# A change to a kernel

A Trainium2 kernel in Tile for eight cores. Each change is traced through the code before it is run; then its result is given, and at the end why.

## The inputs

From the reference program:

~~~python
kernel_name = 'mk_prb_d1_jaxref_r4_476f96'
~~~

The reference program's inputs, by name, type and shape, before any split over the cores:

~~~text
L0_attn_u: bfloat16 [1, 2048, 512]
L0_attn_in_proj_w: bfloat16 [2320, 512]
L0_attn_conv_w: bfloat16 [1280, 4]
L0_attn_conv_b: bfloat16 [1280]
L0_attn_dt_bias: bfloat16 [16]
L0_attn_A_log: bfloat16 [16]
L0_attn_D_skip: bfloat16 [16]
L0_attn_norm_w: bfloat16 [1024]
L0_attn_out_proj_w: bfloat16 [512, 1024]
L0_ffn_w_gate_router: bfloat16 [8, 512]
L0_ffn_w_gate_proj: bfloat16 [8, 192, 512]
L0_ffn_w_up_proj: bfloat16 [8, 192, 512]
L0_ffn_w_down_proj: bfloat16 [8, 512, 192]
~~~

## The kernel

This version passes the check below. Lines that stand in the diff are not repeated here, as marked.

~~~python
# ... lines 1 to 4 stand in the diff
from concourse.libnrt import (
    PhysicalAddress,
    get_dma_mask_from_physical,
    logical_to_physical_core_id,
)
bf16 = mybir.dt.bfloat16
f32 = mybir.dt.float32
u32 = mybir.dt.uint32
ET = mybir.EngineType
AF = mybir.ActivationFunctionType
OP = mybir.AluOpType
GROUPS = [list(range(8))]
PSUM = bass.MemoryType.PSUM
def input_shard_spec():
    return {}
def phys_of(arm, r):
    lg = arm.logical - arm.logical % 8 + r
# ... lines 22 to 109 stand in the diff
        WDB = sb.tile([128, 8, 512], bf16, name="WDB")
        SP.dma_start_transpose(out=WDB[:].rearrange("p e d -> p (e d)")[:, None, :], in_=wd_f[:, 64:192])
        WO = sb.tile([128, 8, 512], bf16, name="WO")
# ... lines 113 to 136 stand in the diff
        xc = sb.tile([128, 4, 259], bf16, name="xc")
        sq = sb.tile([128, 4, 259], bf16, name="sq")
        for k in range(4):
            V.tensor_tensor(out=xc[:, k, :], in0=xT[:, k, 13:272], in1=mean_ps[:, 0:259], op=OP.subtract)
            S.activation(out=sq[:, k, :], in_=xc[:, k, :], func=AF.Square)
        var_ps = ps.tile([128, 512], f32, tag="mm", name="var_ps")
        for k in range(4):
            T.matmul(var_ps[:, 0:259], lhsT=o512, rhs=sq[:, k, :], start=k == 0, stop=k == 3)
        rstd = sb.tile([128, 259], f32, name="rstd")
        S.activation(out=rstd[:], in_=var_ps[:, 0:259], func=AF.Ln, bias=epsc[:, 0:1])
        S.activation(out=rstd[:], in_=rstd[:], func=AF.Exp, scale=-0.5)
        V.tensor_scalar(out=rstd[:, 0:3], in0=rstd[:, 0:3], scalar1=flag[:, 0:1], scalar2=None, op0=OP.mult)
        xn = sb.tile([128, 4, 259], bf16, name="xn")
        for k in range(4):
# ... lines 151 to 212 stand in the diff
        for tt in range(2):
            T.transpose(btp[:, tt * 128 : tt * 128 + 128], BC[:, 0, tt * 128 : tt * 128 + 128], ident)
        V.tensor_copy(out=Btok[:].rearrange("p t n -> p (t n)"), in_=btp[:])
        cbp = pst.tile([128, 512], f32, tag="t", name="cbp")
# ... lines 217 to 350 stand in the diff
            cc.wait_inc(cc.sems[0], inc, acquire=[rcv[:]])
# ... lines 352 to 417 stand in the diff
~~~

## The check

Each version is built for the chip and then run in the instruction-level simulator with its race detector on. The run must end, and the outputs must be finite and agree with the reference within bounds. A version can fail by a data race, a semaphore race, a deadlock, NaN or inf, wrong values, a read of memory that it has not written, or a refusal by the build. The simulator fills memory that was never written with NaN and refuses most reads of bytes that still belong to an earlier tile. Tile gives a tile its slot at its first write; tiles of one tag take their slots in the order in which the code first writes them, while other ready work may be reordered; a deadlock over slots is found when the kernel is built.

## Change 1, to the kernel above

~~~diff
--- before.py
+++ after.py
@@ -1,4 +1,3 @@
-from contextlib import ExitStack
 import ml_dtypes
 import numpy as np
 from concourse import bass, mybir
@@ -22,88 +21,76 @@
     return logical_to_physical_core_id(lg, arm.node_id_4, trn_type="TRN2")
 def consts():
     i = np.arange(128)
-    cb = np.zeros((128, 4, 128), np.float32)
-    cb[:, 0] = np.eye(128)
-    cb[:, 1] = 1.0 / 512
-    cb[:, 2] = i[:, None] <= i[None, :]
-    cb[:, 3] = i[:, None] > i[None, :]
-    cf = np.zeros((128, 2 * 128 + 8), np.float32)
-    cf[:, 0:128] = i[:, None] <= i[None, :]
-    cf[:, 128:256] = 1.0
-    cf[:, 256:264] = np.arange(8)
-    sel = np.zeros((8, 12, 128), np.float32)
-    for j in range(12):
-        for p in range(128):
-            sel[(128 * j + p) // 192, j, p] = 1.0
+    cb = np.zeros((128, 648), np.float32)
+    cb[:, 0:128] = np.eye(128)
+    cb[:, 128:256] = 1.0 / 512
+    cb[:, 256:384] = i[:, None] <= i[None, :]
+    cb[:, 384:512] = 1.0
+    cb[:, 512:640] = np.where(i[:, None] > i[None, :], -1e30, 0.0)
+    cb[:, 640:648] = np.arange(8)
     flag = np.ones((8, 128), np.float32)
     flag[0] = 0.0
-    b = ml_dtypes.bfloat16
-    return cb.astype(b), cf, sel.astype(b), flag
+    return cb.astype(ml_dtypes.bfloat16), flag
 def kernel(tc, ins, outs):
     nc = tc.nc
     V, S, G, T, SP = nc.vector, nc.scalar, nc.gpsimd, nc.tensor, nc.sync
     x = ins["L0_attn_u"][0]
     win = ins["L0_attn_in_proj_w"]
     out = outs[0][0]
-    cbn, cfn, seln, flagn = consts()
+    cbn, flagn = consts()
     cb_d = nc.inline_tensor(cbn, name="cb_d")
-    cf_d = nc.inline_tensor(cfn, name="cf_d")
-    sel_d = nc.inline_tensor(seln, name="sel_d")
     flag_d = nc.inline_tensor(flagn, name="flag_d")
     with (
         tc.sbuf_pool(name="sb", bufs=1) as sb,
         tc.sbuf_pool(name="wk", bufs=3) as wk,
-        ExitStack() as early_stack,
-        ExitStack() as late_stack,
+        tc.tile_pool(name="dram", bufs=1, space=bass.MemoryType.DRAM) as dr,
         tc.tile_pool(name="ps", bufs=4, space=PSUM) as ps,
         tc.tile_pool(name="pst", bufs=2, space=PSUM) as pst,
         tc.tile_pool(name="acc", bufs=2, space=PSUM) as accp,
+        tc.manual_schedule(engines={ET.Activation}),
     ):
-        ea = early_stack.enter_context(tc.sbuf_pool(name="ea", bufs=1))
+        S.preload_act_table_set("natural_log_exp_and_others")
         pid = SP.partition_id()
+        cb = sb.tile([128, 648], bf16, name="cb")
+        S.dma_start(out=cb[:], in_=cb_d[:])
+        ident, o512, tri, ones, neg = (cb[:, i * 128 : i * 128 + 128] for i in range(5))
+        iota8 = cb[:, 640:648]
+        cw = sb.tile([128, 10, 4], bf16, name="cw")
+        S.dma_start(out=cw[:], in_=ins["L0_attn_conv_w"].rearrange("(m p) k -> p m k", p=128))
         xT = sb.tile([128, 4, 272], bf16, name="xT")
         SP.dma_start_transpose(out=xT[:, :, 16:272], in_=x[bass.ds(pid * 256, 256), :])
         SP.dma_start_transpose(out=xT[:, :, 0:16], in_=x[bass.ds(((pid + 7) % 8) * 256 + 240, 16), :])
         flag = sb.tile([128, 1], f32, name="flag")
         SP.dma_start(out=flag[:], in_=flag_d[bass.ds(pid, 1), :].rearrange("a p -> p a"))
-        cb = sb.tile([128, 4, 128], bf16, name="cb")
-        S.dma_start(out=cb[:], in_=cb_d[:])
-        ident, o512, tri, upp = cb[:, 0, :], cb[:, 1, :], cb[:, 2, :], cb[:, 3, :]
-        cf = sb.tile([128, 264], f32, name="cf")
-        S.dma_start(out=cf[:], in_=cf_d[:])
-        triF, onesF, iota8 = cf[:, 0:128], cf[:, 128:256], cf[:, 256:264]
-        cw = sb.tile([128, 10, 4], bf16, name="cw")
-        S.dma_start(out=cw[:], in_=ins["L0_attn_conv_w"].rearrange("(m p) k -> p m k", p=128))
         bcl = sb.tile([128, 3, 16], bf16, name="bcl")
-        for i, n in enumerate(["L0_attn_dt_bias", "L0_attn_A_log", "L0_attn_D_skip"]):
+        for i, n in enumerate(["L0_attn_dt_bias", "L0_attn_A_log"]):
             G.dma_start(out=bcl[:, i, :], in_=ins[n][None, :].to_broadcast([128, 16]))
-        cbias = sb.tile([128, 2], bf16, name="cbias")
-        with nc.allow_non_contiguous_dma(reason="small"):
-            G.dma_start(out=cbias[:], in_=ins["L0_attn_conv_b"][1024:1280].rearrange("(m p) -> p m", p=128))
-        cbrow = sb.tile([1, 1024], bf16, name="cbrow")
-        G.dma_start(out=cbrow[:], in_=ins["L0_attn_conv_b"][None, 0:1024])
+        wr = sb.tile([8, 512], bf16, name="wr")
+        G.dma_start(out=wr[:], in_=ins["L0_ffn_w_gate_router"][:])
+        cbias = sb.tile([128, 10], bf16, name="cbias")
+        Dcol = sb.tile([128, 8], bf16, name="Dcol")
         nw = sb.tile([128, 8], bf16, name="nw")
         with nc.allow_non_contiguous_dma(reason="small"):
+            G.dma_start(out=cbias[:], in_=ins["L0_attn_conv_b"].rearrange("(m p) -> p m", p=128))
+            for i in range(2):
+                G.dma_start(out=Dcol[64 * i : 64 * i + 64, :],
+                            in_=ins["L0_attn_D_skip"].rearrange("(m t) -> t m", t=2)[i : i + 1, :].to_broadcast([64, 8]))
             G.dma_start(out=nw[:], in_=ins["L0_attn_norm_w"].rearrange("(m p) -> p m", p=128))
-        wr = sb.tile([8, 512], bf16, name="wr")
-        G.dma_start(out=wr[:], in_=ins["L0_ffn_w_gate_router"][:])
-        sel = sb.tile([8, 12, 128], bf16, name="sel")
-        G.dma_start(out=sel[:], in_=sel_d[:])
-        xres = sb.tile([128, 2, 512], bf16, name="xres")
-        def wT(name, src, r0, r1, sb=sb):
+        def wT(name, src, r0, r1):
             t = sb.tile([128, 4, r1 - r0], bf16, name=name)
             SP.dma_start_transpose(out=t[:], in_=src[r0:r1, :])
             return t
         W1 = wT("W1", win, 2048, 2320)
-        WX = [wT(f"WX{i}", win, 1024 + 512 * i, 1536 + 512 * i, ea) for i in range(2)]
-        WZ = [wT(f"WZ{i}", win, 512 * i, 512 * i + 512, ea) for i in range(2)]
-        SP.dma_start(out=xres[:], in_=x[bass.ds(pid * 256, 256), :].rearrange("(t p) d -> p t d", p=128))
+        WX = [wT(f"WX{i}", win, 1024 + 512 * i, 1536 + 512 * i) for i in range(2)]
+        WZ = wT("WZ", win, 0, 1024)
+        xres = sb.tile([128, 2, 512], bf16, name="xres")
         wg_f = ins["L0_ffn_w_gate_proj"].rearrange("e f d -> (e f) d")
         wu_f = ins["L0_ffn_w_up_proj"].rearrange("e f d -> (e f) d")
         WG, WU = [], []
-        for i in range(4):
-            WG.append(wT(f"WG{i}", wg_f, 384 * i, 384 * i + 384))
-            WU.append(wT(f"WU{i}", wu_f, 384 * i, 384 * i + 384))
+        for i in range(2):
+            WG.append(wT(f"WG{i}", wg_f, 768 * i, 768 * i + 768))
+            WU.append(wT(f"WU{i}", wu_f, 768 * i, 768 * i + 768))
+        SP.dma_start(out=xres[:], in_=x[bass.ds(pid * 256, 256), :].rearrange("(t p) d -> p t d", p=128))
         wd_f = ins["L0_ffn_w_down_proj"].rearrange("e d f -> (e d) f")
         WDA = sb.tile([128, 8, 512], bf16, name="WDA")
         SP.dma_start_transpose(out=WDA[:].rearrange("p e d -> p (e d)")[:, None, :], in_=wd_f[:, 0:128])
@@ -113,24 +100,20 @@
         SP.dma_start_transpose(out=WO[:], in_=ins["L0_attn_out_proj_w"][:])
         cwf = sb.tile([128, 10, 4], f32, name="cwf")
         V.tensor_copy(out=cwf[:], in_=cw[:])
-        bcf = sb.tile([128, 3, 16], f32, name="bcf")
-        V.tensor_copy(out=bcf[:], in_=bcl[:])
-        onesb = sb.tile([1, 128], bf16, name="onesb")
-        V.memset(onesb[:], 1.0)
-        dg = ea.tile([128, 10, 4, 128], bf16, name="dg")
-        for m in [8, 9]:
-            for k in range(4):
-                V.tensor_scalar(out=dg[:, m, k, :], in0=ident, scalar1=cwf[:, m, k : k + 1], scalar2=None, op0=OP.mult)
-        for m in range(8):
-            for k in range(4):
-                G.tensor_scalar(out=dg[:, m, k, :], in0=ident, scalar1=cwf[:, m, k : k + 1], scalar2=1.0, op0=OP.mult, op1=OP.mult)
-        DI = ea.tile([128, 16, 128], bf16, name="DI")
-        for h in range(16):
-            G.tensor_scalar(out=DI[:, h, :], in0=ident, scalar1=bcf[:, 2, h : h + 1], scalar2=1.0, op0=OP.mult, op1=OP.mult)
         epsc = sb.tile([128, 1], f32, name="epsc")
         V.memset(epsc[:], 1e-5)
         mhalf = sb.tile([128, 1], f32, name="mhalf")
         V.memset(mhalf[:], -0.5)
+        dg = sb.tile([128, 10, 4, 128], bf16, name="dg")
+        def mkdg(m, eng):
+            for k in range(4):
+                c = cwf[:, m, k : k + 1]
+                if eng is S:
+                    S.activation(out=dg[:, m, k, :], in_=ident, func=AF.Copy, scale=c)
+                else:
+                    eng.tensor_scalar(out=dg[:, m, k, :], in0=ident, scalar1=c, scalar2=1.0, op0=OP.mult, op1=OP.mult)
+        for m, e in ((8, V), (9, S), (0, V), (1, S)):
+            mkdg(m, e)
         mean_ps = ps.tile([128, 512], f32, tag="mm", name="mean_ps")
         for k in range(4):
             T.matmul(mean_ps[:, 0:259], lhsT=o512, rhs=xT[:, k, 13:272], start=k == 0, stop=k == 3)
@@ -151,62 +134,134 @@
             V.tensor_tensor(out=xn[:, k, :], in0=xc[:, k, :], in1=rstd[:], op=OP.mult)
         def tok(tt, k):
             return xn[:, k, 3 + tt * 128 : 131 + tt * 128]
+        bcf = sb.tile([128, 2, 16], f32, name="bcf")
+        V.tensor_copy(out=bcf[:], in_=bcl[:, 0:2, :])
+        eA = sb.tile([128, 16], f32, name="eA")
+        S.activation(out=eA[:], in_=bcf[:, 1, :], func=AF.Exp)
         dps = pst.tile([128, 512], f32, tag="t", name="dps")
         for tt in range(2):
             for k in range(4):
                 T.matmul(dps[:, tt * 16 : tt * 16 + 16], lhsT=tok(tt, k), rhs=W1[:, k, 256:272], start=k == 0, stop=k == 3)
-        dv = sb.tile([128, 6, 2, 16], f32, name="dv")
-        u_, a_, dt_, dA, cs_, w2 = (dv[:, i] for i in range(6))
-        V.tensor_tensor(out=u_, in0=dps[:, 0:32].rearrange("p (t h) -> p t h", t=2), in1=bcf[:, 0:1, :].to_broadcast([128, 2, 16]), op=OP.add)
-        V.tensor_scalar(out=a_, in0=u_, scalar1=-1.0, scalar2=None, op0=OP.mult)
-        V.tensor_tensor(out=a_, in0=u_, in1=a_, op=OP.max)
+        dv = sb.tile([128, 10, 32], f32, name="dv")
+        u_, a_, dt_, dl_, cs_, bs_, w2_, w2p, r2, dec_ = (dv[:, i, :] for i in range(10))
+        def th(a):
+            return a.rearrange("p (t h) -> p t h", t=2)
+        V.tensor_tensor(out=th(u_), in0=th(dps[:, 0:32]), in1=bcf[:, 0:1, :].to_broadcast([128, 2, 16]), op=OP.add)
+        V.scalar_tensor_tensor(out=a_, in0=u_, scalar=-1.0, in1=u_, op0=OP.mult, op1=OP.max)
         S.activation(out=a_, in_=a_, func=AF.Exp, scale=-1.0)
         S.activation(out=a_, in_=a_, func=AF.Ln, bias=1.0)
         V.scalar_tensor_tensor(out=dt_, in0=u_, scalar=0.0, in1=a_, op0=OP.max, op1=OP.add)
-        eA = sb.tile([128, 16], f32, name="eA")
-        S.activation(out=eA[:], in_=bcf[:, 1, :], func=AF.Exp)
-        for tt in range(2):
-            V.scalar_tensor_tensor(out=dA[:, tt, :], in0=dt_[:, tt, :], scalar=-1.0, in1=eA[:], op0=OP.mult, op1=OP.mult)
+        dAb = sb.tile([128, 32], bf16, name="dAb")
+        V.scalar_tensor_tensor(out=th(dAb[:]), in0=th(dt_), scalar=-1.0, in1=eA[:].unsqueeze(1).to_broadcast([128, 2, 16]), op0=OP.mult, op1=OP.mult)
+        V.tensor_scalar(out=dl_, in0=dt_, scalar1=1e-30, scalar2=None, op0=OP.max)
+        S.activation(out=dl_, in_=dl_, func=AF.Ln)
         cps = pst.tile([128, 512], f32, tag="t", name="cps")
-        dA2 = dA.rearrange("p t h -> p (t h)")
-        T.matmul(cps[:, 0:32], lhsT=triF, rhs=dA2, start=True, stop=True)
-        T.matmul(cps[:, 32:64], lhsT=onesF, rhs=dA2, start=True, stop=True)
-        cs2 = cs_.rearrange("p t h -> p (t h)")
-        V.tensor_copy(out=cs2, in_=cps[:, 0:32])
-        ex = sb.tile([128, 4, 2, 16], f32, name="ex")
-        e_, dec_, Dt = ex[:, 0], ex[:, 1], ex[:, 2]
-        S.activation(out=e_.rearrange("p t h -> p (t h)"), in_=cps[:, 0:32], func=AF.Exp)
-        S.activation(out=Dt.rearrange("p t h -> p (t h)"), in_=cps[:, 32:64], func=AF.Exp)
-        V.tensor_tensor(out=cs2, in0=cps[:, 32:64], in1=cs2, op=OP.subtract)
-        S.activation(out=dec_.rearrange("p t h -> p (t h)"), in_=cs2, func=AF.Exp)
-        V.tensor_tensor(out=w2, in0=dt_, in1=dec_, op=OP.mult)
-        E = [ea.tile([128, 16, 128], bf16, name=f"E{i}") for i in range(2)]
-        for tt in range(2):
-            for q in range(4):
-                sps = ps.tile([128, 512], f32, tag="mm", name="sps")
-                for i in range(4):
-                    h = 4 * q + i
-                    dU = wk.tile([128, 128], bf16, name="dU", bufs=6)
-                    V.tensor_scalar(out=dU[:], in0=upp, scalar1=dA[:, tt, h : h + 1], scalar2=None, op0=OP.mult)
-                    T.matmul(sps[:, i * 128 : i * 128 + 128], lhsT=dU[:], rhs=tri, start=True, stop=True)
-                S.activation(out=E[tt][:, 4 * q : 4 * q + 4, :].rearrange("p h l -> p (h l)"), in_=sps[:], func=AF.Exp)
-        raw = ea.tile([128, 10, 259], bf16, name="raw")
+        T.matmul(cps[:, 0:32], lhsT=tri, rhs=dAb[:], start=True, stop=True)
+        T.matmul(cps[:, 32:64], lhsT=ones, rhs=dAb[:], start=True, stop=True)
+        V.tensor_tensor(out=bs_, in0=dl_, in1=cps[:, 0:32], op=OP.subtract)
+        V.tensor_copy(out=cs_, in_=cps[:, 0:32])
+        V.tensor_tensor(out=r2, in0=cps[:, 32:64], in1=cs_, op=OP.subtract)
+        eb = sb.tile([128, 32], bf16, name="eb")
+        S.activation(out=eb[:], in_=cps[:, 0:32], func=AF.Exp)
+        Dt = sb.tile([128, 2, 16], f32, name="Dt")
+        S.activation(out=Dt[:].rearrange("p t h -> p (t h)"), in_=cps[:, 32:64], func=AF.Exp)
+        S.activation(out=dec_, in_=r2, func=AF.Exp)
+        V.tensor_tensor(out=w2_, in0=dt_, in1=dec_, op=OP.mult)
+        V.tensor_tensor(out=w2p[:, 0:16], in0=w2_[:, 0:16], in1=Dt[:, 1, :], op=OP.mult)
+        V.tensor_copy(out=w2p[:, 16:32], in_=w2_[:, 16:32])
+        etp = pst.tile([16, 256], bf16, tag="t", name="etp")
+        for tt in range(2):
+            T.transpose(etp[:, tt * 128 : tt * 128 + 128], eb[:, tt * 16 : tt * 16 + 16], ident)
+        eT = sb.tile([16, 256], bf16, name="eT")
+        V.tensor_copy(out=eT[:], in_=etp[:])
+        e_d = dr.tile([16, 256], bf16, name="e_d")
+        G.dma_start(out=e_d[:], in_=eT[:])
+        Ce = sb.tile([128, 16, 256], bf16, name="Ce")
+        G.dma_start(out=Ce[:], in_=e_d[:].unsqueeze(0).to_broadcast([128, 16, 256]))
+        WrT = sb.tile([128, 4, 9], bf16, name="WrT")
+        wrp = pst.tile([128, 4, 8], bf16, tag="t", name="wrp")
+        for k in range(4):
+            T.transpose(wrp[:, k, :], wr[:, k * 128 : k * 128 + 128], ident[0:8, 0:8])
+        V.tensor_copy(out=WrT[:, :, 0:8], in_=wrp[:])
+        V.memset(WrT[:, :, 8:9], 1.0 / 512)
+        rps = pst.tile([128, 512], f32, tag="t", name="rps")
+        for k in range(4):
+            T.matmul(rps[:, 0:8], lhsT=o512, rhs=WrT[:, k, 0:8], start=k == 0, stop=k == 3)
+        for tt in range(2):
+            c0 = 8 + tt * 10
+            for k in range(4):
+                T.matmul(rps[:, c0 : c0 + 9], lhsT=xT[:, k, 16 + tt * 128 : 144 + tt * 128], rhs=WrT[:, k, :], start=k == 0, stop=k == 3)
+            for k in range(4):
+                T.matmul(rps[:, c0 + 9 : c0 + 10], lhsT=sq[:, k, 3 + tt * 128 : 131 + tt * 128], rhs=o512[:, 0:1], start=k == 0, stop=k == 3)
+        rs = sb.tile([128, 64], f32, name="rs")
+        V.tensor_copy(out=rs[:, 0:28], in_=rps[:, 0:28])
+        rr = rs[:, 8:28].rearrange("p (t c) -> p t c", t=2)
+        rt = sb.tile([128, 2, 64], f32, name="rt")
+        ix = sb.tile([128, 2, 8], u32, name="ix")
+        S.activation(out=rt[:, :, 41:42], in_=rr[:, :, 9:10], func=AF.Ln, bias=epsc[:, 0:1])
+        S.activation(out=rt[:, :, 41:42], in_=rt[:, :, 41:42], func=AF.Exp, scale=-0.5)
+        V.tensor_scalar(out=rt[:, :, 40:41], in0=rr[:, :, 8:9], scalar1=-512.0, scalar2=None, op0=OP.mult)
+        for tt in range(2):
+            V.scalar_tensor_tensor(out=rt[:, tt, 0:8], in0=rs[:, 0:8], scalar=rt[:, tt, 40:41], in1=rr[:, tt, 0:8], op0=OP.mult, op1=OP.add)
+            V.max(out=rt[:, tt, 8:16], in_=rt[:, tt, 0:8])
+            V.max_index(out=ix[:, tt, :], in_max=rt[:, tt, 8:16], in_values=rt[:, tt, 0:8])
+        V.tensor_copy(out=rt[:, :, 16:18], in_=ix[:, :, 0:2])
+        V.tensor_tensor(out=rt[:, :, 42:43], in0=rt[:, :, 9:10], in1=rt[:, :, 8:9], op=OP.subtract)
+        V.tensor_tensor(out=rt[:, :, 42:43], in0=rt[:, :, 42:43], in1=rt[:, :, 41:42], op=OP.mult)
+        S.activation(out=rt[:, :, 43:44], in_=rt[:, :, 42:43], func=AF.Exp)
+        V.tensor_scalar(out=rt[:, :, 44:45], in0=rt[:, :, 43:44], scalar1=1.0, scalar2=None, op0=OP.add)
+        V.reciprocal(out=rt[:, :, 44:45], in_=rt[:, :, 44:45])
+        V.tensor_tensor(out=rt[:, :, 45:46], in0=rt[:, :, 43:44], in1=rt[:, :, 44:45], op=OP.mult)
+        for q in range(2):
+            o = rt[:, :, 24 + 8 * q : 32 + 8 * q]
+            V.tensor_tensor(out=o, in0=iota8.unsqueeze(1).to_broadcast([128, 2, 8]), in1=rt[:, :, 16 + q : 17 + q].to_broadcast([128, 2, 8]), op=OP.is_equal)
+            V.tensor_tensor(out=o, in0=o, in1=rt[:, :, 44 + q : 45 + q].to_broadcast([128, 2, 8]), op=OP.mult)
+        wbf = sb.tile([128, 2, 8], bf16, name="wbf")
+        V.tensor_tensor(out=wbf[:], in0=rt[:, :, 24:32], in1=rt[:, :, 32:40], op=OP.add)
+        wtp = pst.tile([8, 256], bf16, tag="t", name="wtp")
+        for tt in range(2):
+            T.transpose(wtp[:, tt * 128 : tt * 128 + 128], wbf[:, tt, :], ident)
+        wTt = sb.tile([8, 256], bf16, name="wTt")
+        V.tensor_copy(out=wTt[:], in_=wtp[:])
+        w_d = dr.tile([8, 256], bf16, name="w_d")
+        G.dma_start(out=w_d[:], in_=wTt[:])
+        wbc = sb.tile([128, 8, 256], bf16, name="wbc")
+        G.dma_start(out=wbc[:], in_=w_d[:].unsqueeze(0).to_broadcast([128, 8, 256]))
+        E = [sb.tile([128, 16, 128], bf16, name=f"E{i}") for i in range(2)]
+        def decay(tt, q):
+            sps = ps.tile([128, 512], f32, tag="mm", name="sps")
+            for i in range(4):
+                h = tt * 16 + 4 * q + i
+                T.matmul(sps[:, i * 128 : i * 128 + 128], lhsT=ident, rhs=neg, start=True, stop=False)
+                T.matmul(sps[:, i * 128 : i * 128 + 128], lhsT=dAb[:, h : h + 1].to_broadcast([128, 128]), rhs=tri, start=False, stop=True)
+            for i in range(4):
+                h = tt * 16 + 4 * q + i
+                S.activation(out=E[tt][:, 4 * q + i, :], in_=sps[:, i * 128 : i * 128 + 128], func=AF.Exp, bias=bs_[:, h : h + 1])
+        raw = sb.tile([128, 10, 259], bf16, name="raw")
         def inproj(m):
             w, c = (W1, (m - 8) * 128) if m >= 8 else (WX[m // 4], (m % 4) * 128)
-            p = ps.tile([128, 512], f32, tag="mm", name="ipp")
+            p = accp.tile([128, 512], f32, tag="acc", name="ipp")
             for k in range(4):
                 T.matmul(p[:, 0:259], lhsT=w[:, k, c : c + 128], rhs=xn[:, k, :], start=k == 0, stop=k == 3)
-            if m % 2:
-                S.activation(out=raw[:, m, :], in_=p[:, 0:259], func=AF.Copy)
-            else:
-                V.tensor_copy(out=raw[:, m, :], in_=p[:, 0:259])
+            V.tensor_copy(out=raw[:, m, :], in_=p[:, 0:259])
+        for m, e in ((2, G), (3, G), (4, V), (5, V), (6, G), (7, V)):
+            mkdg(m, e)
+        order = (8, 9, 0, 1, 2, 3, 4, 5, 6, 7)
+        for i, m in enumerate(order):
+            inproj(m)
+            if i < 8:
+                decay(i // 4, i % 4)
+        S.preload_act_table_set("silu_and_others")
+        cbf = sb.tile([128, 10], f32, name="cbf")
+        V.tensor_copy(out=cbf[:], in_=cbias[:])
+        def conv(m, o):
+            p = ps.tile([128, 512], f32, tag="mm", name="cvp")
+            for k in range(4):
+                T.matmul(p[:, 0:256], lhsT=dg[:, m, k, :], rhs=raw[:, m, k : k + 256], start=k == 0, stop=k == 3)
+            S.activation(out=o, in_=p[:, 0:256], func=AF.Silu, bias=cbf[:, m : m + 1])
         BC = sb.tile([128, 2, 256], bf16, name="BC")
         for m in (8, 9):
-            inproj(m)
-            p = ps.tile([128, 512], f32, tag="mm", name="cvp")
-            for k in range(4):
-                T.matmul(p[:, 0:256], lhsT=dg[:, m, k, :], rhs=raw[:, m, k : k + 256], start=k == 0, stop=k == 3)
-            S.activation(out=BC[:, m - 8, :], in_=p[:, 0:256], func=AF.Silu, bias=cbias[:, m - 8 : m - 7])
+            conv(m, BC[:, m - 8, :])
         Btok = sb.tile([128, 2, 128], bf16, name="Btok")
         CBm = sb.tile([128, 2, 128], bf16, name="CBm")
         btp = pst.tile([128, 256], bf16, tag="t", name="btp")
@@ -217,134 +272,36 @@
         for tt in range(2):
             c = slice(tt * 128, tt * 128 + 128)
             T.matmul(cbp[:, c], lhsT=BC[:, 0, c], rhs=BC[:, 1, c], start=True, stop=True)
-        V.tensor_tensor(out=CBm[:], in0=cbp[:, 0:256].rearrange("p (t l) -> p t l", t=2), in1=cb[:, 2:3, :].to_broadcast([128, 2, 128]), op=OP.mult)
-        for tt in range(2):
-            V.tensor_tensor(out=E[tt][:], in0=E[tt][:], in1=CBm[:, tt : tt + 1, :].to_broadcast([128, 16, 128]), op=OP.mult)
+        V.tensor_copy(out=CBm[:].rearrange("p t l -> p (t l)"), in_=cbp[:, 0:256])
+        xsT = sb.tile([128, 8, 256], bf16, name="xsT")
         for m in range(8):
-            inproj(m)
-        xs = ea.tile([128, 2, 1024], bf16, name="xs")
+            conv(m, xsT[:, m, :])
+        xs = sb.tile([128, 2, 1024], bf16, name="xs")
+        xde = sb.tile([128, 3, 1024], bf16, name="xde")
+        def hb8(ap):
+            return ap.unsqueeze(2).to_broadcast([128, 8, 64])
+        def h8(ap):
+            return ap.rearrange("p (h q) -> p h q", h=8)
         for half in range(2):
+            hsl = slice(half * 512, half * 512 + 512)
             for tt in range(2):
-                p = ps.tile([128, 512], f32, tag="mm", name="cvx")
-                for mm in range(4):
-                    m = half * 4 + mm
-                    T.matmul(p[:, mm * 128 : mm * 128 + 128], lhsT=onesb[:], rhs=cbrow[:, m * 128 : m * 128 + 128], start=True, stop=False)
-                    for k in range(4):
-                        T.matmul(p[:, mm * 128 : mm * 128 + 128], lhsT=raw[:, m, tt * 128 + k : tt * 128 + k + 128], rhs=dg[:, m, k, :], start=False, stop=k == 3)
-                S.activation(out=xs[:, tt, half * 512 : half * 512 + 512], in_=p[:], func=AF.Silu)
-        zs = sb.tile([128, 2, 1024], bf16, name="zs")
+                tp = pst.tile([128, 512], bf16, tag="t", name="xtp")
+                for i in range(4):
+                    T.transpose(tp[:, i * 128 : i * 128 + 128], xsT[:, half * 4 + i, tt * 128 : tt * 128 + 128], ident)
+                w = slice(tt * 16 + half * 8, tt * 16 + half * 8 + 8)
+                V.tensor_tensor(out=h8(xde[:, tt, hsl]), in0=h8(tp[:]), in1=hb8(w2p[:, w]), op=OP.mult)
+                S.activation(out=xs[:, tt, hsl], in_=tp[:], func=AF.Copy)
+        send = sb.tile([128, 8, 132], bf16, name="send")
         for half in range(2):
+            hsl = slice(half * 512, half * 512 + 512)
+            p = ps.tile([128, 512], f32, tag="mm", name="sp_")
             for tt in range(2):
-                p = ps.tile([128, 512], f32, tag="mm", name="zp")
-                for k in range(4):
-                    T.matmul(p[:], lhsT=tok(tt, k), rhs=WZ[half][:, k, :], start=k == 0, stop=k == 3)
-                S.activation(out=zs[:, tt, half * 512 : half * 512 + 512], in_=p[:], func=AF.Silu)
-        send = sb.tile([128, 8, 132], bf16, name="send")
-        yl = sb.tile([128, 2, 1024], f32, name="yl")
-        st0 = sb.tile([128, 1024], f32, name="st0")
-        st1 = ea.tile([128, 1024], f32, name="st1")
-        def hb(ap2):
-            return ap2.unsqueeze(2).to_broadcast([128, 16, 64])
-        for tt in range(2):
-            xdt = wk.tile([128, 16, 64], bf16, name="xdt", bufs=2)
-            xv = xs[:, tt, :].rearrange("p (h q) -> p h q", h=16)
-            V.tensor_tensor(out=xdt[:], in0=xv, in1=hb(dt_[:, tt, :]), op=OP.mult)
-            xde = wk.tile([128, 16, 64], bf16, name="xde", bufs=2)
-            G.tensor_tensor(out=xde[:], in0=xv, in1=hb(w2[:, tt, :]), op=OP.mult)
-            for half in range(2):
-                p = ps.tile([128, 512], f32, tag="mm", name="yp")
-                for i in range(8):
-                    h = half * 8 + i
-                    T.matmul(p[:, i * 64 : i * 64 + 64], lhsT=E[tt][:, h, :], rhs=xdt[:, h, :], start=True, stop=False)
-                    T.matmul(p[:, i * 64 : i * 64 + 64], lhsT=DI[:, h, :], rhs=xv[:, h, :], start=False, stop=True)
-                S.activation(out=yl[:, tt, half * 512 : half * 512 + 512], in_=p[:], func=AF.Copy)
-            for half in range(2):
-                p = ps.tile([128, 512], f32, tag="mm", name="sp_")
-                T.matmul(p[:], lhsT=Btok[:, tt, :], rhs=xde[:].rearrange("p h q -> p (h q)")[:, half * 512 : half * 512 + 512], start=True, stop=True)
-                hsl = slice(half * 512, half * 512 + 512)
-                if tt == 0:
-                    V.tensor_copy(out=st0[:, hsl], in_=p[:])
-                    V.tensor_tensor(out=st1[:, hsl].rearrange("p (h q) -> p h q", h=8), in0=st0[:, hsl].rearrange("p (h q) -> p h q", h=8),
-                                    in1=Dt[:, 1, half * 8 : half * 8 + 8].unsqueeze(2).to_broadcast([128, 8, 64]), op=OP.mult)
-                else:
-                    V.tensor_tensor(out=send[:, half * 4 : half * 4 + 4, 0:128], in0=st1[:, hsl].rearrange("p (s f) -> p s f", s=4),
-                                    in1=p[:].rearrange("p (s f) -> p s f", s=4), op=OP.add)
+                T.matmul(p[:], lhsT=Btok[:, tt, :], rhs=xde[:, tt, hsl], start=tt == 0, stop=tt == 1)
+            S.activation(out=send[:, half * 4 : half * 4 + 4, 0:128], in_=p[:].rearrange("p (s f) -> p s f", s=4), func=AF.Copy)
         Dal = sb.tile([128, 8, 2], f32, name="Dal")
         V.tensor_tensor(out=Dal[:], in0=Dt[:, 0, :].rearrange("p (s f) -> p s f", s=8), in1=Dt[:, 1, :].rearrange("p (s f) -> p s f", s=8), op=OP.mult)
         V.tensor_copy(out=send[:, :, 128:130], in_=Dal[:])
         V.tensor_tensor(out=send[:, :, 130:132], in0=Dal[:], in1=send[:, :, 128:130], op=OP.subtract)
-        WrT = sb.tile([128, 4, 9], bf16, name="WrT")
-        wrp = pst.tile([128, 4, 8], bf16, tag="t", name="wrp")
-        for k in range(4):
-            T.transpose(wrp[:, k, :], wr[:, k * 128 : k * 128 + 128], ident[0:8, 0:8])
-        V.tensor_copy(out=WrT[:, :, 0:8], in_=wrp[:])
-        V.memset(WrT[:, :, 8:9], 1.0 / 512)
-        rps = pst.tile([128, 512], f32, tag="t", name="rps")
-        for k in range(4):
-            T.matmul(rps[:, 0:8], lhsT=o512, rhs=WrT[:, k, 0:8], start=k == 0, stop=k == 3)
-        for tt in range(2):
-            c0 = 8 + tt * 10
-            for k in range(4):
-                T.matmul(rps[:, c0 : c0 + 9], lhsT=xT[:, k, 16 + tt * 128 : 144 + tt * 128], rhs=WrT[:, k, :], start=k == 0, stop=k == 3)
-            for k in range(4):
-                T.matmul(rps[:, c0 + 9 : c0 + 10], lhsT=sq[:, k, 3 + tt * 128 : 131 + tt * 128], rhs=o512[:, 0:1], start=k == 0, stop=k == 3)
-        rs = sb.tile([128, 64], f32, name="rs")
-        V.tensor_copy(out=rs[:, 0:28], in_=rps[:, 0:28])
-        wTt = sb.tile([8, 256], bf16, name="wTt")
-        wtp = pst.tile([8, 256], bf16, tag="t", name="wtp")
-        for tt in range(2):
-            c0 = 8 + tt * 10
-            rt = wk.tile([128, 64], f32, name="rt", bufs=2)
-            ix = wk.tile([128, 8], u32, name="ix", bufs=2)
-            sc, m8, ixf, wa, wb = rt[:, 0:8], rt[:, 8:16], rt[:, 16:24], rt[:, 24:32], rt[:, 32:40]
-            V.tensor_scalar(out=rt[:, 40:41], in0=rs[:, c0 + 8 : c0 + 9], scalar1=-512.0, scalar2=None, op0=OP.mult)
-            V.scalar_tensor_tensor(out=sc, in0=rs[:, 0:8], scalar=rt[:, 40:41], in1=rs[:, c0 : c0 + 8], op0=OP.mult, op1=OP.add)
-            V.tensor_scalar(out=rt[:, 46:47], in0=rs[:, c0 + 9 : c0 + 10], scalar1=1e-5, scalar2=None, op0=OP.add)
-            G.tensor_tensor(out=rt[:, 41:42], in0=rt[:, 46:47], in1=mhalf[:], op=OP.pow)
-            V.max(out=m8, in_=sc)
-            V.max_index(out=ix[:], in_max=m8, in_values=sc)
-            V.tensor_copy(out=ixf, in_=ix[:])
-            V.scalar_tensor_tensor(out=rt[:, 42:43], in0=m8[:, 0:1], scalar=m8[:, 1:2], in1=rt[:, 41:42], op0=OP.subtract, op1=OP.mult)
-            S.activation(out=rt[:, 43:44], in_=rt[:, 42:43], func=AF.Tanh, scale=0.5)
-            V.tensor_scalar(out=rt[:, 44:45], in0=rt[:, 43:44], scalar1=0.5, scalar2=0.5, op0=OP.mult, op1=OP.add)
-            V.tensor_scalar(out=rt[:, 45:46], in0=rt[:, 43:44], scalar1=-0.5, scalar2=0.5, op0=OP.mult, op1=OP.add)
-            V.tensor_scalar(out=wa, in0=iota8, scalar1=ixf[:, 0:1], scalar2=rt[:, 44:45], op0=OP.is_equal, op1=OP.mult)
-            V.tensor_scalar(out=wb, in0=iota8, scalar1=ixf[:, 1:2], scalar2=rt[:, 45:46], op0=OP.is_equal, op1=OP.mult)
-            wbf = wk.tile([128, 8], bf16, name="wbf", bufs=2)
-            V.tensor_tensor(out=wbf[:], in0=wa, in1=wb, op=OP.add)
-            T.transpose(wtp[:, tt * 128 : tt * 128 + 128], wbf[:], ident)
-        V.tensor_copy(out=wTt[:], in_=wtp[:])
-        hT = sb.tile([128, 12, 256], bf16, name="hT")
-        for j in range(12):
-            i, c = j // 3, (j % 3) * 128
-            p = ps.tile([128, 512], f32, tag="mm", name="gup")
-            for k in range(4):
-                T.matmul(p[:, 0:256], lhsT=WG[i][:, k, c : c + 128], rhs=xn[:, k, 3:259], start=k == 0, stop=k == 3)
-            for k in range(4):
-                T.matmul(p[:, 256:512], lhsT=WU[i][:, k, c : c + 128], rhs=xn[:, k, 3:259], start=k == 0, stop=k == 3)
-            wp = pst.tile([128, 512], f32, tag="t", name="wp")
-            T.matmul(wp[:, 0:256], lhsT=sel[:, j, :], rhs=wTt[:], start=True, stop=True)
-            sg = wk.tile([128, 256], bf16, name="sg")
-            S.activation(out=sg[:], in_=p[:, 0:256], func=AF.Silu)
-            sw = wk.tile([128, 256], bf16, name="sw")
-            V.tensor_tensor(out=sw[:], in0=sg[:], in1=wp[:, 0:256], op=OP.mult)
-            V.tensor_tensor(out=hT[:, j, :], in0=sw[:], in1=p[:, 256:512], op=OP.mult)
-        WDM = sb.tile([128, 4, 512], bf16, name="WDM")
-        for i in range(4):
-            V.tensor_copy(out=WDM[0:64, i, :], in_=WDB[64:128, 2 * i, :])
-            S.activation(out=WDM[64:128, i, :], in_=WDA[0:64, 2 * i + 1, :], func=AF.Copy)
-        mx = sb.tile([128, 2, 512], f32, name="mx")
-        for tt in range(2):
-            p = accp.tile([128, 512], f32, tag="acc", name="dn")
-            for j in range(12):
-                i = j // 3
-                w = (WDA[:, 2 * i, :], WDM[:, i, :], WDB[:, 2 * i + 1, :])[j % 3]
-                T.matmul(p[:], lhsT=hT[:, j, tt * 128 : tt * 128 + 128], rhs=w, start=j == 0, stop=j == 11)
-            V.tensor_tensor(out=mx[:, tt, :], in0=p[:], in1=xres[:, tt, :], op=OP.add)
-        nwf = sb.tile([128, 8], f32, name="nwf")
-        V.tensor_copy(out=nwf[:], in_=nw[:])
-        for m in range(8):
-            G.tensor_scalar(out=WO[:, m, :], in0=WO[:, m, :], scalar1=nwf[:, m : m + 1], scalar2=1.0, op0=OP.mult, op1=OP.mult)
         rcv = sb.tile([128, 8, 132], bf16, name="rcv")
         with tc.collective(replica_groups=GROUPS, shared_outs=[rcv[:]], sems=1) as cc:
             inc = cc.remote_dma_broadcast_einops(rcv[:], send[:], remote_sem=cc.sems[0], rearrange="R P S F -> S P R F")
@@ -352,66 +309,122 @@
         pre = sb.tile([128, 8, 128], f32, name="pre")
         preb = sb.tile([128, 8, 128], bf16, name="preb")
         V.memset(preb[:, 0, :], 0.0)
-        V.tensor_copy(out=pre[:, 1, :], in_=rcv[:, 0, 0:128])
         Df = sb.tile([128, 8, 2], f32, name="Df")
-        V.tensor_tensor(out=Df[:], in0=rcv[:, :, 128:130], in1=rcv[:, :, 130:132], op=OP.add)
-        for r in range(2, 8):
-            for j in range(2):
-                c = slice(j * 64, j * 64 + 64)
-                V.scalar_tensor_tensor(out=pre[:, r, c], in0=pre[:, r - 1, c], scalar=Df[:, r - 1, j : j + 1], in1=rcv[:, r - 1, c], op0=OP.mult, op1=OP.add)
-        S.activation(out=preb[:, 1:8, :], in_=pre[:, 1:8, :], func=AF.Copy)
+        with tc.high_priority():
+            V.tensor_tensor(out=Df[:], in0=rcv[:, :, 128:130], in1=rcv[:, :, 130:132], op=OP.add)
+            V.tensor_copy(out=pre[:, 1, :], in_=rcv[:, 0, 0:128])
+            for r in range(2, 8):
+                for j in range(2):
+                    c = slice(j * 64, j * 64 + 64)
+                    V.scalar_tensor_tensor(out=pre[:, r, c], in0=pre[:, r - 1, c], scalar=Df[:, r - 1, j : j + 1], in1=rcv[:, r - 1, c], op0=OP.mult, op1=OP.add)
+            V.tensor_copy(out=preb[:, 1:8, :], in_=pre[:, 1:8, :])
         prv0 = sb.tile([128, 8, 128], bf16, name="prv0")
         with tc.collective(replica_groups=GROUPS, shared_outs=[prv0[:]], sems=1) as cc:
             inc = cc.remote_dma_broadcast_einops(prv0[:], preb[:], remote_sem=cc.sems[0], rearrange="R P S F -> S P R F")
             cc.wait_inc(cc.sems[0], inc, acquire=[prv0[:]])
+        zs = sb.tile([128, 8, 256], bf16, name="zs")
+        for mm in range(4):
+            p = ps.tile([128, 512], f32, tag="mm", name="zp")
+            for j in range(2):
+                m = mm * 2 + j
+                for k in range(4):
+                    T.matmul(p[:, j * 256 : j * 256 + 256], lhsT=WZ[:, k, m * 128 : m * 128 + 128], rhs=xn[:, k, 3:259], start=k == 0, stop=k == 3)
+            S.activation(out=zs[:, 2 * mm : 2 * mm + 2, :].rearrange("p m l -> p (m l)"), in_=p[:], func=AF.Silu)
+        Dcf = sb.tile([128, 8], f32, name="Dcf")
+        V.tensor_copy(out=Dcf[:], in_=Dcol[:])
+        xDz = sb.tile([128, 8, 256], bf16, name="xDz")
+        for m in range(8):
+            G.tensor_scalar(out=xDz[:, m, :], in0=xsT[:, m, :], scalar1=Dcf[:, m : m + 1], scalar2=1.0, op0=OP.mult, op1=OP.mult)
+            G.tensor_tensor(out=xDz[:, m, :], in0=xDz[:, m, :], in1=zs[:, m, :], op=OP.mult)
+        st0 = sb.tile([128, 1024], f32, name="st0")
+        V.tensor_tensor(out=xde[:, 2, :].rearrange("p (h q) -> p h q", h=16), in0=xs[:, 0, :].rearrange("p (h q) -> p h q", h=16),
+                        in1=w2_[:, 0:16].unsqueeze(2).to_broadcast([128, 16, 64]), op=OP.mult)
+        for half in range(2):
+            hsl = slice(half * 512, half * 512 + 512)
+            p = ps.tile([128, 512], f32, tag="mm", name="sp0")
+            T.matmul(p[:], lhsT=Btok[:, 0, :], rhs=xde[:, 2, hsl], start=True, stop=True)
+            S.activation(out=st0[:, hsl], in_=p[:], func=AF.Copy)
+        for tt in range(2):
+            V.tensor_tensor(out=E[tt][:], in0=E[tt][:], in1=CBm[:, tt : tt + 1, :].to_broadcast([128, 16, 128]), op=OP.mult)
+        hT = sb.tile([128, 12, 256], bf16, name="hT")
+        for j in range(12):
+            i, c = j // 6, (j % 6) * 128
+            p = ps.tile([128, 512], f32, tag="mm", name="gup")
+            for k in range(4):
+                T.matmul(p[:, 0:256], lhsT=WG[i][:, k, c : c + 128], rhs=xn[:, k, 3:259], start=k == 0, stop=k == 3)
+            for k in range(4):
+                T.matmul(p[:, 256:512], lhsT=WU[i][:, k, c : c + 128], rhs=xn[:, k, 3:259], start=k == 0, stop=k == 3)
+            sg = wk.tile([128, 256], bf16, name="sg")
+            S.activation(out=sg[:], in_=p[:, 0:256], func=AF.Silu)
+            sw = wk.tile([128, 256], bf16, name="sw")
+            e0 = 2 * (j // 3)
+            if j % 3 == 1:
+                for q in range(2):
+                    c = slice(64 * q, 64 * q + 64)
+                    V.tensor_tensor(out=sw[c], in0=sg[c], in1=wbc[c, e0 + q, :], op=OP.mult)
+            else:
+                V.tensor_tensor(out=sw[:], in0=sg[:], in1=wbc[:, e0 + j % 3 // 2, :], op=OP.mult)
+            V.tensor_tensor(out=hT[:, j, :], in0=sw[:], in1=p[:, 256:512], op=OP.mult)
+        WDM = sb.tile([128, 4, 512], bf16, name="WDM")
+        for i in range(4):
+            V.tensor_copy(out=WDM[0:64, i, :], in_=WDB[64:128, 2 * i, :])
+            V.tensor_copy(out=WDM[64:128, i, :], in_=WDA[0:64, 2 * i + 1, :])
+        nwf = sb.tile([128, 8], f32, name="nwf")
+        V.tensor_copy(out=nwf[:], in_=nw[:])
+        for m in range(8):
+            G.tensor_scalar(out=WO[:, m, :], in0=WO[:, m, :], scalar1=nwf[:, m : m + 1], scalar2=1.0, op0=OP.mult, op1=OP.mult)
+        V.tensor_tensor(out=Ce[:], in0=Ce[:], in1=BC[:, 1:2, :].to_broadcast([128, 16, 256]), op=OP.mult)
+        prv1 = sb.tile([128, 1024], bf16, name="prv1")
         p0 = prv0[:].rearrange("p s f -> p (s f)")
-        prv1 = sb.tile([128, 1024], bf16, name="prv1")
-        tmp = wk.tile([128, 16, 64], f32, name="tmp", bufs=1)
-        V.tensor_tensor(out=tmp[:], in0=p0.rearrange("p (h q) -> p h q", h=16), in1=hb(Dt[:, 0, :]), op=OP.mult)
-        V.tensor_tensor(out=prv1[:], in0=tmp[:].rearrange("p h q -> p (h q)"), in1=st0[:], op=OP.add)
-        early_stack.close()
-        la = late_stack.enter_context(tc.sbuf_pool(name="la", bufs=2, reuse_waits="tile"))
+        tmp = pre[:].rearrange("p r f -> p (r f)")
+        V.tensor_tensor(out=tmp.rearrange("p (h q) -> p h q", h=16), in0=p0.rearrange("p (h q) -> p h q", h=16),
+                        in1=Dt[:, 0, :].unsqueeze(2).to_broadcast([128, 16, 64]), op=OP.mult)
+        V.tensor_tensor(out=prv1[:], in0=tmp, in1=st0[:], op=OP.add)
+        mx = sb.tile([128, 2, 512], f32, name="mx")
         fo = sb.tile([128, 2, 512], bf16, name="fo")
-        for tt in range(2):
+        g = sb.tile([128, 2, 8, 512], bf16, name="g")
+        out_v = out.rearrange("(r t p) d -> t p r d", p=128, t=2)
+        for tt in range(2):
+            ts_ = slice(tt * 128, tt * 128 + 128)
+            p = accp.tile([128, 512], f32, tag="acc", name="dn")
+            for j in range(12):
+                i = j // 3
+                w = (WDA[:, 2 * i, :], WDM[:, i, :], WDB[:, 2 * i + 1, :])[j % 3]
+                T.matmul(p[:], lhsT=hT[:, j, ts_], rhs=w, start=j == 0, stop=j == 11)
+            V.tensor_tensor(out=mx[:, tt, :], in0=p[:], in1=xres[:, tt, :], op=OP.add)
             pv = p0 if tt == 0 else prv1[:]
-            y = la.tile([128, 1024], f32, name="y", bufs=2)
-            yb = la.tile([128, 1024], bf16, name="yb", bufs=2)
+            yb = sb.tile([128, 8, 128], bf16, name=f"yb{tt}")
+            yq = xde[:, tt, :].rearrange("p (m l) -> p m l", m=8)
             for half in range(2):
-                hsl = slice(half * 512, half * 512 + 512)
-                p = ps.tile([128, 512], f32, tag="mm", name="yo")
-                T.matmul(p[:], lhsT=BC[:, 1, tt * 128 : tt * 128 + 128], rhs=pv[:, hsl], start=True, stop=True)
-                V.tensor_tensor(out=y[:, hsl].rearrange("p (h q) -> p h q", h=8), in0=p[:].rearrange("p (h q) -> p h q", h=8),
-                                in1=e_[:, tt, half * 8 : half * 8 + 8].unsqueeze(2).to_broadcast([128, 8, 64]), op=OP.mult)
-                V.tensor_tensor(out=y[:, hsl], in0=y[:, hsl], in1=yl[:, tt, hsl], op=OP.add)
-                V.tensor_tensor(out=yb[:, hsl], in0=y[:, hsl], in1=zs[:, tt, hsl], op=OP.mult)
-            ssq = wk.tile([128, 2], f32, name="ssq", bufs=2)
-            S.activation(out=y[:], in_=yb[:], func=AF.Square, accum_out=ssq[:, 0:1])
-            V.tensor_scalar(out=ssq[:, 1:2], in0=ssq[:, 0:1], scalar1=1.0 / 1024, scalar2=1e-5, op0=OP.mult, op1=OP.add)
-            G.tensor_tensor(out=ssq[:, 0:1], in0=ssq[:, 1:2], in1=mhalf[:], op=OP.pow)
-            yT = la.tile([128, 8, 128], bf16, name="yT", bufs=2)
-            for half in range(2):
-                tp = pst.tile([128, 512], bf16, tag="t", name="ytp")
-                for i in range(4):
-                    m = half * 4 + i
-                    T.transpose(tp[:, i * 128 : i * 128 + 128], yb[:, m * 128 : m * 128 + 128], ident)
-                if half:
-                    V.tensor_copy(out=yT[:, 4:8, :].rearrange("p m l -> p (m l)"), in_=tp[:])
-                else:
-                    S.activation(out=yT[:, 0:4, :].rearrange("p m l -> p (m l)"), in_=tp[:], func=AF.Copy)
+                msl = slice(half * 4, half * 4 + 4)
+                p = ps.tile([128, 512], f32, tag="mm", name="yp")
+                for h in range(half * 8, half * 8 + 8):
+                    o = p[64 * (h % 2) : 64 * (h % 2) + 64, (h // 2 % 4) * 128 : (h // 2 % 4) * 128 + 128]
+                    T.matmul(o, lhsT=xs[:, tt, h * 64 : h * 64 + 64], rhs=E[tt][:, h, :], start=True, stop=False)
+                    T.matmul(o, lhsT=pv[:, h * 64 : h * 64 + 64], rhs=Ce[:, h, ts_], start=False, stop=True)
+                V.tensor_tensor(out=yb[:, msl, :], in0=p[:].rearrange("p (m l) -> p m l", m=4), in1=zs[:, msl, ts_], op=OP.mult)
+                V.tensor_tensor(out=yb[:, msl, :], in0=yb[:, msl, :], in1=xDz[:, msl, ts_], op=OP.add)
+                S.activation(out=yq[:, msl, :], in_=yb[:, msl, :], func=AF.Square)
             p = accp.tile([128, 512], f32, tag="acc", name="op")
             for m in range(8):
-                T.matmul(p[:], lhsT=yT[:, m, :], rhs=WO[:, m, :], start=m == 0, stop=m == 7)
+                T.matmul(p[:], lhsT=yb[:, m, :], rhs=WO[:, m, :], start=m == 0, stop=m == 7)
+            ss = pst.tile([128, 512], f32, tag="t", name="ss")
+            for m in range(8):
+                T.matmul(ss[:, 0:1], lhsT=yq[:, m, :], rhs=ones[:, 0:1], start=m == 0, stop=m == 7)
+            ssq = wk.tile([128, 2], f32, name="ssq", bufs=2)
+            V.tensor_scalar(out=ssq[:, 1:2], in0=ss[:, 0:1], scalar1=1.0 / 1024, scalar2=1e-5, op0=OP.mult, op1=OP.add)
+            G.tensor_tensor(out=ssq[:, 0:1], in0=ssq[:, 1:2], in1=mhalf[:], op=OP.pow)
             V.scalar_tensor_tensor(out=fo[:, tt, :], in0=p[:], scalar=ssq[:, 0:1], in1=mx[:, tt, :], op0=OP.mult, op1=OP.add)
-        g = la.tile([128, 8, 2, 512], bf16, name="g", bufs=1)
-        with tc.collective(replica_groups=GROUPS, shared_outs=[g[:]], sems=1) as cc:
-            for arm in tc.SwitchCoreId([ET.Pool], n=512):
-                me = arm.logical % 8
-                src, dst = phys_of(arm, me), phys_of(arm, 0)
-                pa = PhysicalAddress.from_phys(dst)
-                cc.remote_dma_fused([bass.RemoteDMATransfer(
-                    dma_engine_mask=get_dma_mask_from_physical(src, dst), srcs=[fo[:].rearrange("p t d -> p (t d)")],
-                    dsts=[bass.Dst(g[:, me].rearrange("p t d -> p (t d)"), rid=pa.rid, pnc=pa.pnc, write_sem=cc.sems[0].sem)])])
-                if me == 0:
-                    cc.wait_inc(cc.sems[0], sum(get_dma_mask_from_physical(phys_of(arm, q), dst).bit_count() for q in range(8)), acquire=[g[:]])
-        with tc.If(pid == 0):
-            SP.dma_start(out=out.rearrange("(r t p) d -> p r t d", p=128, t=2), in_=g[:])
+            with tc.collective(replica_groups=GROUPS, shared_outs=[g[:, tt]], sems=1, alternate_barrier_sems=True) as cc:
+                for arm in tc.SwitchCoreId([ET.Pool], n=512):
+                    me = arm.logical % 8
+                    src, dst = phys_of(arm, me), phys_of(arm, 0)
+                    pa = PhysicalAddress.from_phys(dst)
+                    cc.remote_dma_fused([bass.RemoteDMATransfer(
+                        dma_engine_mask=get_dma_mask_from_physical(src, dst), srcs=[fo[:, tt, :]],
+                        dsts=[bass.Dst(g[:, tt, me, :], rid=pa.rid, pnc=pa.pnc, write_sem=cc.sems[0].sem)])])
+                    if me == 0:
+                        cc.wait_inc(cc.sems[0], sum(get_dma_mask_from_physical(phys_of(arm, q), dst).bit_count() for q in range(8)), acquire=[g[:, tt]])
+        for tt in range(2):
+            with tc.If(pid == 0):
+                SP.dma_start(out=out_v[tt], in_=g[:, tt])
~~~

### Trace

1. The hunks, in order.
 - Imports: `ExitStack` goes.
 - Constants: `cf`, `sel` and `upp` go; `cb` becomes [128,648] with `ident`, `o512`, `tri`, `ones`, `neg`, `iota8`.
 - Pools: the early and late pools go, so every such tile sits in `sb`; a DRAM pool `dr` and `manual_schedule` on Activation come in.
 - Loads: `Dcol`, a ten-column `cbias`, `WZ` as one tile, `WG` and `WU` as two tiles each.
 - `dg` is built by V, S and G through `mkdg`.
 - The dt vectors, the decay matrices (`neg` plus a broadcast `dAb`), and the `e_d` and `w_d` round trips through DRAM.
 - Router batched over `tt` and moved earlier; `inproj` moves to tag "acc"; the x convolution becomes channel-major (`xsT`).
 - State sent from one accumulated PSUM group; scan in `high_priority`; output formed transposed (`yb`); final gather split in two.

2. Removed names. `ExitStack`, `ea`, `la`, `hb`, `cf`, `sel`, `DI`, `upp`, `e_`, `yl`, `st1`: does a later line still read one? The new tail uses `hb8`, `h8`, `Ce`, `xDz`, `tmp` from `pre`, and explicit `unsqueeze`. `mhalf`, `epsc`, `sq`, `xn` and `flag` remain written. None dangles.

3. SBUF with no pool reuse, in bytes per partition.
 - Small loads and `xT`: 4728. `W1` 2176, `WX` 8192, `WZ` 8192, `xres` 2048, `WG`+`WU` 24576, `WDA`+`WDB` 16384, `WO` 8192: running 74488.
 - `cwf` and constants 168, `dg` 10240, `xc`+`sq`+`rstd`+`xn` 7252: 92148.
 - `bcf`, `eA`, `dv`, `dAb`, `eb`, `Dt`, `eT`, `Ce`: 10432, giving 102580.
 - Router tiles with `wbc`: 5544, giving 108124. `E` 8192, `raw`+`cbf` 5220, `BC`+`Btok`+`CBm` 2048: 123584.
 - `xsT`, `xs`, `xde` 14336; `send`, `Dal`, `rcv` 4288; `pre`, `preb`, `Df`, `prv0` 8256: 150464.
 - `zs`, `Dcf`, `xDz`, `st0` 12320; `hT`, `WDM`, `nwf`, `prv1` 12320: 175104. `mx`, `fo`, `g`, two `yb` 26624: 201728.
 - `wk`: `sg` and `sw` 3072, `ssq` 16: 204816.
 The Trainium skill's SBUF page leaves about 208 KiB, 212992. The margin is about 8,000; padding some 70 tiles to 32 bytes costs well under 2 KiB. It fits.

4. PSUM banks: 4 + 2 + 2 = 8. `etp`, `wtp`, `xtp` stay within one bank each.

5. Can the fixed Activation order close a cycle over slots? In code order each "mm" tile is consumed before four more are needed: `sps` by four Exp, `cvp` by Silu, `sp_` by Copy, `zp` by Silu, `gup` by S then V. "acc" `ipp` is drained by V immediately. "t" runs dps, cps, etp, wrp, rps, wtp, btp, cbp, four xtp, two ss, each read soon after. Code order itself is a valid execution, slots are given in that order, and Activation follows it, so an earlier tile never waits for a later one.

6. Does V, stalled by `high_priority` on `rcv`, block its own supply? `send` needs `Dal` and V copies that precede the collective by data; nothing feeding `send` reads `rcv`. No cycle on any core.

7. Decay values. `lhsT=ident, rhs=neg` gives -1e30 for s>l. The second matmul gives sum over k of dA[k]·(k<=l) = cs[l] for every row s. Bias `bs_` = ln dt[s] - cs[s]. Exp gives dt[s]·exp(cs[l]-cs[s]) where s<=l, and zero otherwise. Does ln of zero appear? `dl_` is floored at 1e-30, so about -69. Overflow at s>l? -1e30 dominates before Exp. Finite. Groups at i=0..3 each open and close before the next `start`, so the bit clearing of a later `start` touches only finished columns.

8. Is dA in bf16 too coarse? `cps` and the decay matmul use the same `dAb`, so diagonal terms cancel; a difference of 2 carries at most about 0.4% error. Tolerable.

9. `mkdg(9, S)` and `mkdg(1, S)`: Copy with `scale=c`, c an f32 [128,1] pointer. The skill's ScalarE page gives ACTIVATE pointer scales, and `cwf` is copied earlier on V. Legal on that statement; `G` works only in SBUF.

10. Broadcast paths. `eT`[16,256] goes to `e_d`, then to all 128 partitions as `Ce`; the read follows the write by a tile dependency in DRAM. Same for `w_d` and `wbc`. Expert mapping: j=0 gives expert 0, j=1 splits at partition 64 into 0 and 1, j=2 gives 1, j=11 gives 6 + 2//2 = 7. `c` is reassigned inside j=1 only after its weight use.

11. Router. `rps` columns 0:28 are all written (8, 10, 10). Difference m1-m0 times rstd, p = exp, weights 1/(1+p) and p/(1+p): the old tanh form. `rt` columns 40–45 each have a writer before a reader.

12. State. `w2p` for tt=0 holds w2·Dt[1]; summing tt=0 and 1 in PSUM equals the old st1 + second chunk. `xde[:, 2]` uses plain `w2_` for `st0`, which feeds `prv1`. `yq` reuses `xde[:, tt]` and `tmp` reuses `pre`; both are write-after-read on tracked tiles. `pre[:, 0]` is never read before `tmp` overwrites all of it.

13. Output. h=0 writes partitions 0:64 columns 0:128; h=1 partitions 64:128 same columns; h=7 partitions 64:128 columns 384:512; h=8 starts a new tile. Does h=2's `start` clear h=0's bits early? h=0's second matmul has issued before, and matmuls complete in program order on the skill's TensorE page. Rows 64·(h%2)+q with m=h//2 match `xsT`, `zs`, `xDz` and `WO`. D times x times zs is added after gating, equal to gating the sum. `Dcol` halves hold D[2m] and D[2m+1], matching. `ss` sums over 1024 channels into [tokens,1].

14. Engine rules: every V op has at most one PSUM input; in the j%3==1 halves `sg`, `wbc` and `sw` all start at partition 64 for q=1. WDM copies have one input, so a cross-quadrant copy is no pair.

15. Activation sets: Square, Ln, Exp, Copy before `silu_and_others`; Silu, Copy, Square after. No Exp comes later.

16. Two gathers. `g[:, 0]` and `g[:, 1]` are disjoint, as are `fo[:, 0]` and `fo[:, 1]`; each has its own `sems=1` and core 0 waits for the sum of eight mask counts. Could barrier increments of the second gather meet a wait of the first? `alternate_barrier_sems=True` names that case; the implementation is not printed, so this stays as residual doubt. The output view `t p r d` at tt matches `g[:, tt]` [128,8,512], and it is read only where pid is 0.

17. No certain fault appeared. The riskiest access is the pair of adjacent remote writes into `g`, closed by the per-gather `cc.wait_inc(... acquire=[g[:, tt]])` and distinct halves; the next is SBUF, closed by 204816 below about 208 KiB. The forecast is a pass, with doubt in the barrier semaphores and the builder's manual schedule.

Verdict before the run: it passes the check (chance of passing: 74 in 100).

### Result

The version passed the check.

## Why change 1 passed

A near version produced NaN or inf:

~~~text
concourse.bass_interp.WorkerFailure: Worker process crashed during simulation: 1 (exit code 1), 2 (exit code 1), 3 (exit code 1), 4 (exit code 1), 5 (exit code 1), 6 (exit code 1), 7 (exit code 1), 8 (exit code 1)
Worker 1 raised bass_rust.NonfiniteError: dt.float32@sps_401_set+384:[[512, 128], [1, 128]]_acted has 1747 nonfinite elements, 10.662841796875%
(The other workers' errors are in this exception's `raised`, and on stderr.)
~~~

From that version to this one (the hunks that bear on the fault; one other is left out):

~~~diff
--- before.py
+++ after.py
@@ -27,4 +27,5 @@
     cb[:, 256:384] = i[:, None] <= i[None, :]
     cb[:, 384:512] = 1.0
+    cb[:, 512:640] = np.where(i[:, None] > i[None, :], -1e30, 0.0)
     cb[:, 640:648] = np.arange(8)
     flag = np.ones((8, 128), np.float32)
@@ -53,5 +54,5 @@
         cb = sb.tile([128, 648], bf16, name="cb")
         S.dma_start(out=cb[:], in_=cb_d[:])
-        ident, o512, tri, ones = (cb[:, i * 128 : i * 128 + 128] for i in range(4))
+        ident, o512, tri, ones, neg = (cb[:, i * 128 : i * 128 + 128] for i in range(5))
         iota8 = cb[:, 640:648]
         cw = sb.tile([128, 10, 4], bf16, name="cw")
@@ -232,5 +233,6 @@
             for i in range(4):
                 h = tt * 16 + 4 * q + i
-                T.matmul(sps[:, i * 128 : i * 128 + 128], lhsT=dAb[:, h : h + 1].to_broadcast([128, 128]), rhs=tri, start=True, stop=True)
+                T.matmul(sps[:, i * 128 : i * 128 + 128], lhsT=ident, rhs=neg, start=True, stop=False)
+                T.matmul(sps[:, i * 128 : i * 128 + 128], lhsT=dAb[:, h : h + 1].to_broadcast([128, 128]), rhs=tri, start=False, stop=True)
             for i in range(4):
                 h = tt * 16 + 4 * q + i
@@ -271,5 +273,5 @@
             c = slice(tt * 128, tt * 128 + 128)
             T.matmul(cbp[:, c], lhsT=BC[:, 0, c], rhs=BC[:, 1, c], start=True, stop=True)
-        V.tensor_tensor(out=CBm[:], in0=cbp[:, 0:256].rearrange("p (t l) -> p t l", t=2), in1=tri.unsqueeze(1).to_broadcast([128, 2, 128]), op=OP.mult)
+        V.tensor_copy(out=CBm[:].rearrange("p t l -> p (t l)"), in_=cbp[:, 0:256])
         xsT = sb.tile([128, 8, 256], bf16, name="xsT")
         for m in range(8):
@@ -344,5 +346,5 @@
             S.activation(out=st0[:, hsl], in_=p[:], func=AF.Copy)
         for tt in range(2):
-            V.scalar_tensor_tensor(out=E[tt][:], in0=E[tt][:], scalar=1e30, in1=CBm[:, tt : tt + 1, :].to_broadcast([128, 16, 128]), op0=OP.min, op1=OP.mult)
+            V.tensor_tensor(out=E[tt][:], in0=E[tt][:], in1=CBm[:, tt : tt + 1, :].to_broadcast([128, 16, 128]), op=OP.mult)
         hT = sb.tile([128, 12, 256], bf16, name="hT")
         for j in range(12):
~~~

The exposed spot is the Exp in `decay`. For s>l its exponent is cs[l]-cs[s]+ln dt[s]. Each dA is negative, so cs falls along the chunk and this exponent can grow without limit. `rhs=neg` with `lhsT=ident` puts -1e30 on exactly those entries, and the `dAb` matmul with `start=False` adds to it before the Exp reads the bank. The masked entries therefore become 0, and `CBm` needs no `tri`.

The near version had only the `dAb` matmul with `start=True, stop=True`. It masked later, with `tri` in `CBm`, and clamped `E` with `scalar=1e30` and `OP.min`, both after the Exp. The message names `sps_401_set+384:[[512, 128], [1, 128]]_acted`: the i=3 slice of an `sps` tile as activated. 1747 of 128·128 = 16384 is the printed 10.66%, and fewer than the 8128 entries with s>l. The simulator rejects a non-finite activation result, so a later clamp cannot help. That rule comes from the message, and the overflow itself follows from the code. Whether the clamp would have rescued the near version on a chip is not run.

The trace in hindsight. The forecast was right. Step 7 decided it: it asked about overflow at s>l and closed it with "-1e30 dominates before Exp", which is the line the near version lacks. The byte sum in step 3 recounts to 204816, about 8,000 below the limit of about 208 KiB. Step 8's "Tolerable" was an estimate and step 16 rested on builder code that is not printed. The pass settles both for this check, along with the scheduling doubt in step 17. Step 17 ranked the writes into `g` as riskiest, while the near version broke in the decay.

To carry over. When a change moves a causal mask across an exponential whose exponent on the masked entries can grow without limit, check that those entries are made very negative or otherwise bounded before the Exp, because a clamp or mask applied to its output comes after the non-finite value that the simulator rejects.
